# A change to a kernel

A Trainium2 kernel in raw Bass. Each change is traced through the code before it is run; then its result is given, and at the end why.

## The inputs

From the reference program:

~~~python
kernel_name = 'mk_adj_preln_d2_adj_r2_9ce8bd'
~~~

The reference program's inputs, by name, type and shape:

~~~text
x: float32 [2048, 512]
adj: float32 [2048, 2048]
L1_gnn_adj_scaling_factor: float32 []
L1_gnn_weight: float32 [512, 512]
L1_gnn_wgt_alpha: float32 []
L1_gnn_act_alpha: float32 []
L1_gnn_act_alpha2: float32 []
~~~

## The kernel

This version passes the check below. Lines that stand in the diff are not repeated here, as marked.

~~~python
from contextlib import ExitStack
import concourse.bass as bass
from concourse import mybir
ALU = mybir.AluOpType
ACT = mybir.ActivationFunctionType
AX_X = mybir.AxisListType.X
F32 = mybir.dt.float32
F32R = mybir.dt.float32r
BF16 = mybir.dt.bfloat16
P = 128
GROUP = 4
RING = 2
STAGE = 4
LN_EPS = 1e-5
ACT_LEVELS = 15.0
WGT_LEVELS = 7.0
ROUND = 12582912.0
FREE = 1
TINY = 2.0 ** -100
def chain_plans(starts):
    plans = {"act": {}, "dve": {}, "pe": {}}
    for j, s in enumerate(starts):
        for eng, parts in (("dve", ((s, 0), (s + 1, 1), (s + 2, 2), (s + 6, 3))),
                           ("act", ((s, 0), (s + 1, 1), (s + 4, 2), (s + 6, 3))),
                           ("pe", ((s + 2, 2), (s + 4, 3)))):
            for k, part in parts:
                plans[eng].setdefault(k, []).append((j, part))
    return plans
def wait_for(eng, sem, value):
    if isinstance(value, int) and value <= 0:
        return
    eng.wait_ge(sem, value)
def gnn_layers_kernel(
    nc: bass.Bass,
    x: bass.AP,
    adj: bass.AP,
    weight: bass.AP,
    params: bass.AP,
    out: bass.AP,
):
    N, D = x.shape
    NB = N // P
    NG = NB // GROUP
    DC = D // P
    GC = GROUP * P
    STEPS = NG * NB
    assert N % (P * GROUP) == 0 and D == 512 and NB == NG * GROUP and DC == GROUP
    u_dram = nc.dram_tensor("u_scratch", [N, D], F32).ap()
    x1_dram = nc.dram_tensor("x1_scratch", [N, D], F32).ap()
    adj_rows = adj.rearrange("(k p) n -> p k n", p=P)
    x_rows = x.rearrange("(k p) d -> p k d", p=P)
    u_rows = u_dram.rearrange("(k p) d -> p k d", p=P)
    x1_rows = x1_dram.rearrange("(k p) d -> p k d", p=P)
    out_rows = out.rearrange("(k p) d -> p k d", p=P)
    w_rows = weight.rearrange("(c p) n -> p c n", p=P)
    plans = chain_plans([1, 4, 6, 9])
    last_plans = chain_plans([1, 3, 5, 7])
    LINKS_LAYERNORM = 6
    LINKS_CHAINS = 10 * GROUP
    with ExitStack() as ctx:
        def sb(name, shape, dt, where=ctx):
            return where.enter_context(nc.sbuf_tensor(name, shape, dt))
        def pb(name, shape, dt):
            return ctx.enter_context(nc.psum_tensor(name, shape, dt))
        def sem(name):
            return ctx.enter_context(nc.semaphore(name))
        adjT = sb("adjT", [P, NB, N], F32)
        with ExitStack() as left:
            vec = sb("vec", [P, NB, D], F32, left)
        sq_wide = sb("sq_wide", [P, NB, D], F32R)
        wq = sb("wq", [P, DC, D], BF16)
        ident16 = sb("ident16", [P, P], BF16)
        par = sb("par", [P, 4], F32)
        ipar = sb("ipar", [P, 4], F32)
        delta = sb("delta", [P, 4], F32)
        kappa = sb("kappa", [P, 1], F32)
        dinv = sb("dinv", [P, NB], F32)
        stats = sb("stats", [P, GROUP, 6], F32)
        mv = sb("mv", [P, GROUP, 2], F32)
        var_ = sb("var_", [P, NB], F32)
        root = sb("root", [P, NB], F32)
# ... lines 82 to 113 stand in the diff
        a_loaded = [sem(f"a_loaded{i}") for i in range(STAGE)]
        ident_made = sem("ident_made")
        ident_zeroed = sem("ident_zeroed")
        ones_made = sem("ones_made")
        a_rowsummed = sem("a_rowsummed")
        bank_filled = [sem(f"bank_filled{i}") for i in range(GROUP)]
        bank_drained = [sem(f"bank_drained{i}") for i in range(GROUP)]
        w_stat = sem("w_stat")
        w_total = sem("w_total")
        w_mean = sem("w_mean")
        var_made = sem("var_made")
# ... lines 125 to 130 stand in the diff
        b_loaded = [sem(f"b_loaded{i}") for i in range(STAGE)]
        b_formed = sem("b_formed")
        hi_made = sem("hi_made")
        lo_made = sem("lo_made")
        vhi_made = sem("vhi_made")
        vlo_made = sem("vlo_made")
        steps_done = sem("steps_done")
        acc_ready = sem("acc_ready")
        acc_drained = sem("acc_drained")
        u_made = sem("u_made")
        u_stored = sem("u_stored")
        u_loaded = [sem(f"u_loaded{i}") for i in range(NG)]
        xr_loaded = [sem(f"xr_loaded{i}") for i in range(GROUP)]
        x1_stored = [sem(f"x1_stored{i}") for i in range(GROUP)]
        x1_loaded = [sem(f"x1_loaded{i}") for i in range(GROUP)]
        out_stored = [sem(f"out_stored{i}") for i in range(GROUP)]
        h2_made = sem("h2_made")
        h2q_made = sem("h2q_made")
        h2qT_ready = sem("h2qT_ready")
# ... lines 150 to 168 stand in the diff
                    wait_for(sp, a_rowsummed, piece - STAGE + 1)
# ... lines 170 to 181 stand in the diff
                    wait_for(sp, lo_made, step(0, q, k) - STAGE + 1)
                    sp.dma_start(b_stage[:, k % STAGE, :],
                                 adj_rows[:, k, bass.ds(q * GC, GC)]).then_inc(b_loaded[k % STAGE], 16)
                    if k == 7 and not (isinstance(q, int) and q == 0):
                        store_u(q - 1)
            def store_u(q):
                sp.wait_ge(u_made, GROUP * (q + 1))
                sp.dma_start(u_rows[:, bass.ds(q * GROUP, GROUP), :], rows[:, :, :]).then_inc(u_stored, 16)
            load_b(0)
            with sp.Fori(1, NG) as q:
                load_b(q)
            for g in range(NG - 1):
                sp.wait_ge(vlo_made, step(0, NG - 1, GROUP * (g + 1)))
                sp.wait_ge(vhi_made, step(0, NG - 1, GROUP * (g + 1)))
                if g == 0:
                    sp.wait_ge(u_stored, 16 * (FREE + NG - 1))
                sp.dma_start(vec[:, g * GROUP:(g + 1) * GROUP, :],
                             u_rows[:, g * GROUP:(g + 1) * GROUP, :]).then_inc(u_loaded[g], 16)
            store_u(NG - 1)
            sp.wait_ge(u_stored, 16 * (FREE + NG))
            sp.wait_ge(vlo_made, STEPS)
            sp.wait_ge(vhi_made, STEPS)
            sp.dma_start(vec[:, NB - GROUP:NB, :], u_rows[:, NB - GROUP:NB, :]).then_inc(u_loaded[NG - 1], 16)
            for j in range(GROUP):
                sp.dma_start(rows[:, j, :], x_rows[:, j, :]).then_inc(xr_loaded[j], 16)
            def store_x1(q):
                for j in range(GROUP):
                    sp.wait_ge(acc_drained, GROUP * (NG + q) + j + 1)
                    sp.dma_start(x1_rows[:, bass.ds(q * GROUP + j, 1), :], rows[:, j:j + 1, :]
                                 ).then_inc(x1_stored[j], 16)
            with sp.Fori(1, NG) as q:
                store_x1(q - 1)
                for j in range(GROUP):
                    sp.wait_ge(sq_made, GROUP * (q - 1) + j + 1)
                    sp.dma_start(rows[:, j:j + 1, :], x_rows[:, bass.ds(q * GROUP + j, 1), :]
                                 ).then_inc(xr_loaded[j], 16)
            store_x1(NG - 1)
            for j in range(GROUP):
                sp.wait_ge(sq_made, GROUP * (NG - 1) + j + 1)
                sp.wait_ge(x1_stored[j], 16 * NG)
                sp.dma_start(rows[:, j, :], x1_rows[:, j, :]).then_inc(x1_loaded[j], 16)
            def store_out(q):
                for j in range(GROUP):
                    sp.wait_ge(acc_drained, GROUP * (2 * NG + q) + j + 1)
                    sp.dma_start(out_rows[:, bass.ds(q * GROUP + j, 1), :], rows[:, j:j + 1, :]
                                 ).then_inc(out_stored[j], 16)
            with sp.Fori(1, NG) as q:
                store_out(q - 1)
                for j in range(GROUP):
                    sp.wait_ge(out_stored[j], 16 * q)
                    sp.dma_start(rows[:, j:j + 1, :], x1_rows[:, bass.ds(q * GROUP + j, 1), :]
                                 ).then_inc(x1_loaded[j], 16)
            store_out(NG - 1)
            for j in range(GROUP):
                sp.wait_ge(out_stored[j], 16 * NG)
        @block.gpsimd
        def _(pool):
            nc.gpsimd.memset(ident32[:, :], 0.0).then_inc(ident_zeroed, 1)
            nc.gpsimd.memset(ident16[:, :], 0.0).then_inc(ident_zeroed, 1)
            nc.gpsimd.memset(ones[:, :], 1.0).then_inc(ones_made, 1)
            pool.wait_ge(ident_zeroed, 2)
            for m in (ident32, ident16):
                nc.gpsimd.affine_select(out=m[:, :], in_=m[:, :], compare_op=ALU.not_equal, fill=1.0,
                                        base=0, pattern=[[-1, P]], channel_multiplier=1
                                        ).then_inc(ident_made, 1)
            def split_low(phase, q):
                for k in range(NB):
                    n = step(phase, q, k)
                    pool.wait_ge(vhi_made, n + 1)
                    wait_for(pool, steps_done, n - RING + 1)
                    nc.gpsimd.tensor_tensor(vlo[:, k % RING, :], vec[:, k, :], vhi32[:, k % RING, :],
                                            ALU.subtract).then_inc(vlo_made, 1)
            for phase in range(2):
                split_low(phase, 0)
# ... lines 256 to 262 stand in the diff
        def _(act):
# ... lines 264 to 317 stand in the diff
                    nc.scalar.activation(rows[:, j, :], rows[:, j, :], ACT.Relu, bias=nbias[:, 0:1],
                                         scale=rs[:, 0:1]).then_inc(h2_made, 1)
                elif part == 2:
                    act.wait_ge(h2qT_ready, i + FREE + 1)
                    act.wait_ge(sup_ready, i + FREE)
                    nc.scalar.activation(h2qT[:, :, :], t16[:, 0:D].rearrange("p (c r) -> p c r", c=DC),
                                         ACT.Copy).then_inc(h2qT_made, 1)
                else:
                    act.wait_ge(sup_ready, i + FREE + 1)
                    nc.scalar.activation(rows[:, j, :], sup[:, :], ACT.Relu, scale=delta[:, 2:3]
# ... lines 328 to 334 stand in the diff
            with act.Fori(1, NG) as q:
                group(0, q, {})
            group(1, 0, {})
            with act.Fori(1, NG) as q:
                group(1, q, plans["act"], q - 1)
            group(2, 0, last_plans["act"], NG - 1)
            with act.Fori(1, NG) as q:
                group(2, q, {})
        @block.vector
        def _(dve):
            links = [0, 0]
            rounds = [0]
            def link(ins):
                links[1] += 1
                ins.then_inc(link_sem, 1)
                dve.wait_ge(link_sem, rounds[0] + links[0] + links[1])
            def links_close(times, per=None):
                assert per is None or links[1] == per, links
                links[0] += links[1] * times
                links[1] = 0
                rounds[0] = 0
            def rsqrt(width, requests):
                v, y, a = var_[:, 0:width], rs[:, 0:width], newton[:, 0:width]
                dve.wait_ge(root_made, requests)
                link(nc.vector.reciprocal(y, root[:, 0:width]))
                link(nc.vector.tensor_tensor(a, y, v, ALU.mult))
                link(nc.vector.tensor_tensor(a, a, y, ALU.mult))
                link(nc.vector.tensor_scalar(a, a, -0.5, 1.5, ALU.mult, ALU.add))
                link(nc.vector.tensor_tensor(y, y, a, ALU.mult))
            dve.wait_ge(params_loaded, 16)
            link(nc.vector.reciprocal(ipar[:, :], par[:, :]))
            link(nc.vector.tensor_scalar(delta[:, 0:1], par[:, 2:3], 1.0 / ACT_LEVELS, None, ALU.mult))
            link(nc.vector.tensor_scalar(delta[:, 1:2], par[:, 1:2], 1.0 / WGT_LEVELS, None, ALU.mult))
            link(nc.vector.tensor_tensor(delta[:, 2:3], delta[:, 0:1], delta[:, 1:2], ALU.mult))
# ... lines 369 to 419 stand in the diff
                phase0(rg)
            links_close(NG - 1, LINKS_LAYERNORM)
            for b in range(GROUP):
                dve.wait_ge(bank_drained[b], NG * NG)
            dve.wait_ge(a_rowsummed, NG * NG)
            link(nc.vector.tensor_reduce(out=rowsum[:, :], in_=rowpart[:, :, :].rearrange("p c b -> p b c"),
                                         op=ALU.add, axis=AX_X))
            link(nc.vector.tensor_reduce(out=colsum[:, :], in_=colpart[:, :].rearrange("p (c b) -> p b c", c=NG),
                                         op=ALU.add, axis=AX_X))
# ... lines 429 to 453 stand in the diff
                    dve.wait_ge(acc_ready, (GROUP - 1) * (phase * NG + q) + b + 1)
                else:
                    dve.wait_ge(steps_done, step(phase, q, NB))
            def drain(phase, q):
                for b in range(GROUP):
                    wait_bank(phase, q, b)
                    if phase == 0:
                        if b == 0:
                            dve.wait_ge(u_stored, 16 * (q + FREE))
                        nc.vector.scalar_tensor_tensor(
                            out=rows[:, b:b + 1, :], in0=acc[:, b:b + 1, :], scalar=0.5,
                            in1=vec[:, bass.ds(q * GROUP + b, 1), :],
                            op0=ALU.mult, op1=ALU.add).then_inc(acc_drained, 1)
                    elif phase == 1:
                        dve.wait_ge(xr_loaded[b], 16 * (q + 1))
                        nc.vector.tensor_tensor(rows[:, b, :], rows[:, b, :], acc[:, b, :], ALU.add
                                                ).then_inc(acc_drained, 1)
                    else:
                        dve.wait_ge(x1_loaded[b], 16 * (q + 1))
                        nc.vector.scalar_tensor_tensor(
                            out=rows[:, b, :], in0=acc[:, b, :], scalar=kappa[:, 0:1], in1=rows[:, b, :],
                            op0=ALU.mult, op1=ALU.add).then_inc(acc_drained, 1)
            def scale_u(q):
                for b in range(GROUP):
                    dve.wait_ge(acc_drained, GROUP * q + b + 1)
                    nc.vector.tensor_scalar(rows[:, b, :], rows[:, b, :], dinv[:, bass.ds(q * GROUP + b, 1)],
                                            None, ALU.mult).then_inc(u_made, 1)
            def quantise(tile, inverse, result):
                link(nc.vector.tensor_scalar(tile, tile, inverse, 1.0, ALU.mult, ALU.min))
                link(nc.vector.tensor_scalar(tile, tile, ACT_LEVELS, ROUND, ALU.mult, ALU.add))
                return nc.vector.tensor_scalar(result, tile, -ROUND, None, ALU.add)
            def chain(g, j, part):
                i = g * GROUP + j
                if part == 0:
                    dve.wait_ge(acc_drained, NG * GROUP + i + 1)
                    nc.vector.bn_stats(out=stats[:, 0, :], in_=rows[:, j, :])
                    dve.drain()
                    link(nc.vector.bn_aggr(out=mv[:, 0, :], in_=stats[:, 0, :]))
# ... lines 492 to 498 stand in the diff
                elif part == 2:
                    dve.wait_ge(h2_made, i + 1)
                    dve.wait_ge(h2qT_ready, i + FREE)
                    quantise(rows[:, j, :], ipar[:, 2:3], h2q[:, :]).then_inc(h2q_made, 1)
                else:
                    dve.wait_ge(sup_made, i + FREE + 1)
                    quantise(rows[:, j:j + 1, :], ipar[:, 3:4], sq[:, bass.ds(i, 1), :]
                             ).then_inc(sq_made, 1)
            def group(phase, q, drained, plan, g=None):
                if not isinstance(q, int):
                    rounds[0] = (q - 1) * LINKS_CHAINS
                for k in range(0, NB, 2):
                    if phase == 0:
                        form_b(q, k)
                        form_b(q, k + 1)
                    split_low(phase, q, k)
                    if k == 0 and drained:
                        drain(*drained)
# ... lines 517 to 527 stand in the diff
            links_close(1, 0)
            with dve.Fori(1, NG) as q:
                group(1, q, (1, q - 1), plans["dve"], q - 1)
            links_close(NG - 1, LINKS_CHAINS)
            group(2, 0, (1, NG - 1), last_plans["dve"], NG - 1)
            links_close(1, LINKS_CHAINS)
            with dve.Fori(1, NG) as q:
                group(2, q, (2, q - 1), {})
            drain(2, NG - 1)
        @block.tensor
        def _(pe):
# ... lines 539 to 550 stand in the diff
                    pe.wait_ge(a_loaded[cg], 16 * (rg + 1))
                    for kk in range(GROUP):
                        wait_for(pe, bank_drained[kk], piece)
                        for r in range(GROUP):
                            ins = nc.tensor.transpose(bank[kk][:, r * P:(r + 1) * P],
                                                      a_stage[:, cg, r, kk * P:(kk + 1) * P], ident32[:, :])
                        ins.then_inc(bank_filled[kk], 1)
            phase0(0)
            with pe.Fori(1, NG) as rg:
# ... lines 560 to 584 stand in the diff
                    elif last:
                        ins.then_inc(acc_ready, 1)
            def chain(i, part):
                if part == 2:
                    pe.wait_ge(h2q_made, i + 1)
                    pe.wait_ge(h2qT_made, i + FREE)
                    for c in range(DC):
                        ins = nc.tensor.transpose(t16[:, c * P:(c + 1) * P], h2q[:, c * P:(c + 1) * P],
                                                  ident16[:, :])
                    ins.then_inc(h2qT_ready, 1)
                elif part == 3:
                    pe.wait_ge(h2qT_made, i + FREE + 1)
                    pe.wait_ge(sup_made, i + FREE)
                    for c in range(DC):
                        ins = nc.tensor.matmul(sup[:, :], h2qT[:, c, :], wq[:, c, :],
                                               start=c == 0, stop=c == DC - 1)
                    ins.then_inc(sup_ready, 1)
# ... lines 602 to 613 stand in the diff
            group(2, 0, last_plans["pe"], NG - 1)
            with pe.Fori(1, NG) as q:
                group(2, q, {})
_OUTS = [((2048, 512), "float32")]
def kernel(**inputs):
    import numpy as _np
    import concourse.bacc as _bacc
    from concourse import mybir as _mybir
    from concourse.bass_utils import run_bass_kernel_spmd as _run
    def scalar(name):
        return _np.asarray(inputs[name]).reshape(1, 1)
    params = _np.ascontiguousarray(_np.broadcast_to(_np.concatenate(
        [scalar("L1_gnn_adj_scaling_factor"), scalar("L1_gnn_wgt_alpha"), scalar("L1_gnn_act_alpha"),
         scalar("L1_gnn_act_alpha2")], axis=1), (P, 4)))
    given = {"x": inputs["x"], "adj": inputs["adj"], "weight": inputs["L1_gnn_weight"], "params": params}
    nc = _bacc.Bacc("TRN2", target_bir_lowering=False, num_devices=1)
    arrays, args = {}, []
    for name, a in given.items():
        a = _np.ascontiguousarray(a)
        arrays[f"in_{name}_dram"] = a
        args.append(nc.dram_tensor(f"in_{name}_dram", a.shape, _mybir.dt.from_np(a.dtype), kind="ExternalInput").ap())
    for i, (shape, dtype) in enumerate(_OUTS):
        dt = _mybir.dt.from_np(_np.dtype(dtype))
        args.append(nc.dram_tensor(f"out_{i}_dram", shape, dt, kind="ExternalOutput").ap())
    gnn_layers_kernel(nc, *args)
    r = _run(nc, [arrays], core_ids=[0])
    return r.results[0]["out_0_dram"]
~~~

## The check

Each version is built for the chip and then run in the instruction-level simulator with its race detector on. The run must end, and the outputs must be finite and agree with the reference within bounds. A version can fail by a data race, a semaphore race, a deadlock, NaN or inf, wrong values, a read of memory that it has not written, or a refusal by the build. The simulator fills memory that was never written with NaN and refuses most reads of bytes that still belong to an earlier tile.

## Change 1, to the kernel above

~~~diff
--- before.py
+++ after.py
@@ -82,32 +82,41 @@
         rs = sb("rs", [P, NB], F32)
         newton = sb("newton", [P, NB], F32)
         nbias = sb("nbias", [P, GROUP], F32)
+        ones = sb("ones", [P, P], F32)
+        wst = sb("wst", [P, 2 * DC + 2], F32)
         with ExitStack() as early:
             a_stage = sb("a_stage", [P, STAGE, GROUP, GC], F32, early)
-            w_sb = sb("w_sb", [P, DC, D], F32, early)
             ident32 = sb("ident32", [P, P], F32, early)
-            ones = sb("ones", [P, P], F32, early)
             rowpart = sb("rowpart", [P, NG, NB], F32, early)
             colpart = sb("colpart", [P, NG * NB], F32, early)
             rowsum = sb("rowsum", [P, NB], F32, early)
             colsum = sb("colsum", [P, NB], F32, early)
             deg = sb("deg", [P, NB], F32, early)
-            wst = sb("wst", [P, 8], F32, early)
-        hi = sb("hi", [P, RING, GC], F32R)
-        lo = sb("lo", [P, RING, GC], F32R)
-        vhi = sb("vhi", [P, RING, D], F32R)
-        vlo = sb("vlo", [P, RING, D], F32R)
+        halves = sb("halves", [P, 4 * RING, D], F32R)
+        hi, lo, vhi, vlo = (halves[:, i * RING:(i + 1) * RING, :] for i in range(4))
+        hi_wide, lo_wide = (halves[:, i * 2 * RING:(i + 1) * 2 * RING, :] for i in range(2))
         rows = sb("rows", [P, GROUP, D], F32)
         h2q = sb("h2q", [P, D], BF16)
         h2qT = sb("h2qT", [P, DC, P], BF16)
         with ExitStack() as first:
             b_stage = sb("b_stage", [P, STAGE, GC], F32, first)
+            w_sb = sb("w_sb", [P, DC, D], F32, first)
         sq = sb("sq", [P, NB, D], BF16)
         acc = pb("acc", [P, GROUP, D], F32)
         bank = [pb(f"bank{i}", [P, GC], F32) for i in range(GROUP)]
         sup = bank[0]
         t16 = bank[1][:, :].bitcast(BF16)
-        hi32, vhi32 = hi[:].bitcast(F32), vhi[:].bitcast(F32)
+        vhi32 = vhi.bitcast(F32)
+        def step(phase, q, k):
+            return phase * STEPS + q * NB + k
+        def slots(phase, q, k):
+            n = step(phase, q, k)
+            if phase < 2:
+                return hi[:, k % RING, :], lo[:, k % RING, :], n - RING + 1
+            free = n - 2 * RING + 1
+            if isinstance(q, int):
+                free = max(free, min(n - RING + 1, 2 * STEPS))
+            return hi_wide[:, k % (2 * RING), :], lo_wide[:, k % (2 * RING), :], free
         params_loaded = sem("params_loaded")
         w_loaded = sem("w_loaded")
         x_loaded = sem("x_loaded")
@@ -125,6 +134,7 @@
         root_made = sem("root_made")
         norm_made = sem("norm_made")
         h_made = sem("h_made")
+        dinv_made = sem("dinv_made")
         g_made = sem("g_made")
         wq_made = sem("wq_made")
         link_sem = sem("link_sem")
@@ -150,19 +160,15 @@
         h2qT_made = sem("h2qT_made")
         sup_ready = sem("sup_ready")
         sup_made = sem("sup_made")
+        sq_widened_act = sem("sq_widened_act")
         sq_widened = sem("sq_widened")
         sq_made = sem("sq_made")
-        def step(phase, q, k):
-            return phase * STEPS + q * NB + k
+        root_degree, root_weights, root_block = NG + 1, NG + 2, NG + 3
         block = ctx.enter_context(nc.Block())
         @block.sync
         def _(sp):
             sp.sem_inc(u_stored, FREE * 16)
             def load_adj(rg):
-                if not isinstance(rg, int):
-                    sp.wait_ge(x_loaded, 16 * rg)
-                sp.dma_start(vec[:, bass.ds(rg * GROUP, GROUP), :],
-                             x_rows[:, bass.ds(rg * GROUP, GROUP), :]).then_inc(x_loaded, 16)
                 for cg in range(NG):
                     piece = rg * NG + cg
                     wait_for(sp, bank_filled[GROUP - 1], piece - STAGE + 1)
@@ -170,12 +176,16 @@
                     sp.dma_start(a_stage[:, cg, :, :],
                                  adj_rows[:, bass.ds(rg * GROUP, GROUP), cg * GC:(cg + 1) * GC]
                                  ).then_inc(a_loaded[cg], 16)
+                if not isinstance(rg, int):
+                    sp.wait_ge(x_loaded, 16 * rg)
+                sp.dma_start(vec[:, bass.ds(rg * GROUP, GROUP), :],
+                             x_rows[:, bass.ds(rg * GROUP, GROUP), :]).then_inc(x_loaded, 16)
             load_adj(0)
             with sp.Fori(1, NG) as rg:
                 load_adj(rg)
+            sp.dma_start(w_sb[:, :, :], w_rows).then_inc(w_loaded, 16)
             sp.wait_ge(bank_filled[GROUP - 1], NG * NG)
             sp.wait_ge(a_rowsummed, NG * NG)
-            sp.wait_ge(wq_made, 1)
             def load_b(q):
                 for k in range(NB):
                     wait_for(sp, hi_made, step(0, q, k) - STAGE + 1)
@@ -256,7 +266,7 @@
                 with pool.Fori(1, NG) as q:
                     split_low(phase, q)
             pool.wait_ge(vhi_made, 2 * STEPS)
-            for k in range(NB):
+            for k in range(NB // 2, NB):
                 pool.wait_ge(sq_made, k + 1)
                 nc.gpsimd.tensor_copy(sq_wide[:, k, :], sq[:, k, :]).then_inc(sq_widened, 1)
         @block.scalar
@@ -264,54 +274,71 @@
             act.sem_inc(h2qT_made, FREE)
             act.sem_inc(sup_made, FREE)
             act.dma_start(par[:, :], params[:, :]).then_inc(params_loaded, 16)
-            act.dma_start(w_sb[:, :, :], w_rows).then_inc(w_loaded, 16)
-            act.wait_ge(w_loaded, 16)
-            nc.scalar.activation(acc[:, :, :], w_sb[:, :, :], ACT.Copy, accum_out=wst[:, 0:1]
-                                 ).then_inc(w_stat, 1)
-            act.wait_ge(w_mean, 1)
-            nc.scalar.activation(acc[:, :, :], w_sb[:, :, :], ACT.Square, bias=wst[:, 2:3],
-                                 accum_out=wst[:, 1:2]).then_inc(w_stat, 1)
             def take_root(count, width):
                 act.wait_ge(var_made, count)
                 nc.scalar.activation(root[:, 0:width], var_[:, 0:width], ACT.Sqrt).then_inc(root_made, 1)
-            take_root(1, 1)
             def phase0(rg):
-                take_root(rg + 2, GROUP)
+                for cg in range(NG):
+                    for kk in range(GROUP):
+                        kb = cg * GROUP + kk
+                        act.wait_ge(bank_filled[kk], rg * NG + cg + 1)
+                        nc.scalar.activation(adjT[:, kb, bass.ds(rg * GC, GC)], bank[kk][:, :], ACT.Copy,
+                                             accum_out=colpart[:, bass.ds(rg * NB + kb, 1)]
+                                             ).then_inc(bank_drained[kk], 1)
+                take_root(rg + 1, GROUP)
                 act.wait_ge(norm_made, rg + 1)
                 for j in range(GROUP):
                     tile = vec[:, bass.ds(rg * GROUP + j, 1), :]
                     nc.scalar.activation(tile, tile, ACT.Relu, bias=nbias[:, j:j + 1],
                                          scale=rs[:, j:j + 1]).then_inc(h_made, 1)
-                for cg in range(NG):
-                    for kk in (0, 2):
-                        kb = cg * GROUP + kk
-                        act.wait_ge(bank_filled[kk], rg * NG + cg + 1)
-                        nc.scalar.activation(adjT[:, kb, bass.ds(rg * GC, GC)], bank[kk][:, :], ACT.Copy,
-                                             accum_out=colpart[:, bass.ds(rg * NB + kb, 1)]
-                                             ).then_inc(bank_drained[kk], 1)
             phase0(0)
             with act.Fori(1, NG) as rg:
                 phase0(rg)
-            take_root(NG + 2, NB)
+            take_root(root_degree, NB)
+            act.wait_ge(dinv_made, 1)
             def split_high(phase, q, k):
                 n = step(phase, q, k)
-                wait_for(act, steps_done, n - RING + 1)
+                hi_slot, _, free = slots(phase, q, k)
+                static = isinstance(q, int)
+                if phase == 0 and static:
+                    nc.scalar.activation(vec[:, k, :], vec[:, k, :], ACT.Copy, scale=dinv[:, k:k + 1]
+                                         ).then_inc(g_made, 1)
+                wait_for(act, steps_done, free)
+                if phase < 2:
+                    if phase == 0 and static:
+                        act.wait_ge(g_made, k + 1)
+                    if phase == 1 and static and k % GROUP == 0:
+                        act.wait_ge(u_loaded[k // GROUP], 16)
+                    nc.scalar.activation(vhi[:, k % RING, :], vec[:, k, :], ACT.Copy).then_inc(vhi_made, 1)
                 if phase == 0:
                     act.wait_ge(b_formed, n + 1)
                     piece = b_stage[:, k % STAGE, :]
                 else:
                     piece = adjT[:, k, bass.ds(q * GC, GC)]
-                nc.scalar.activation(hi[:, k % RING, :], piece, ACT.Copy).then_inc(hi_made, 1)
-                if phase < 2:
-                    if phase == 0 and isinstance(q, int):
-                        act.wait_ge(g_made, k + 1)
-                    if phase == 1 and isinstance(q, int) and k % GROUP == 0:
-                        act.wait_ge(u_loaded[k // GROUP], 16)
-                    nc.scalar.activation(vhi[:, k % RING, :], vec[:, k, :], ACT.Copy).then_inc(vhi_made, 1)
+                nc.scalar.activation(hi_slot, piece, ACT.Copy).then_inc(hi_made, 1)
+            def weight_sums(k):
+                if 2 <= k < 2 + DC:
+                    if k == 2:
+                        act.wait_ge(w_loaded, 16)
+                    nc.scalar.activation(bank[3][:, :], w_sb[:, k - 2, :], ACT.Copy,
+                                         accum_out=wst[:, k - 2:k - 1]).then_inc(w_stat, 1)
+                elif 8 <= k < 8 + DC:
+                    if k == 8:
+                        act.wait_ge(w_mean, 1)
+                    nc.scalar.activation(bank[3][:, :], w_sb[:, k - 8, :], ACT.Square,
+                                         bias=wst[:, 2 * DC:2 * DC + 1],
+                                         accum_out=wst[:, DC + k - 8:DC + k - 7]).then_inc(w_stat, 1)
+                elif k == 13:
+                    take_root(root_weights, 1)
+            def widen(k):
+                if k == 0:
+                    act.wait_ge(vlo_made, 2 * STEPS)
+                act.wait_ge(sq_made, k + 1)
+                nc.scalar.activation(sq_wide[:, k, :], sq[:, k, :], ACT.Copy).then_inc(sq_widened_act, 1)
             def chain(g, j, part):
                 i = g * GROUP + j
                 if part == 0:
-                    take_root(NG + 3 + i, 1)
+                    take_root(root_block + i, 1)
                 elif part == 1:
                     act.wait_ge(norm_made, NG + 1 + i)
                     act.wait_ge(x1_stored[j], 16 * (g + 1))
@@ -328,7 +355,11 @@
                                          ).then_inc(sup_made, 1)
             def group(phase, q, plan, g=None):
                 for k in range(NB):
+                    if phase == 2 and isinstance(q, int) and k < NB // 2:
+                        widen(k)
                     split_high(phase, q, k)
+                    if phase == 0 and isinstance(q, int):
+                        weight_sums(k)
                     for j, part in plan.get(k, ()):
                         chain(g, j, part)
             group(0, 0, {})
@@ -369,51 +400,30 @@
             link(nc.vector.tensor_scalar(delta[:, 3:4], par[:, 3:4], 1.0 / ACT_LEVELS, None, ALU.mult))
             link(nc.vector.tensor_tensor(kappa[:, :], par[:, 0:1], ipar[:, 0:1], ALU.mult))
             link(nc.vector.tensor_tensor(kappa[:, :], kappa[:, :], delta[:, 3:4], ALU.mult))
-            dve.wait_ge(w_total, 1)
-            nc.vector.tensor_scalar(wst[:, 2:3], bank[0][:, 0:1], -1.0 / (D * D), None, ALU.mult
-                                    ).then_inc(w_mean, 1)
-            dve.wait_ge(w_total, 2)
-            nc.vector.tensor_scalar(var_[:, 0:1], bank[0][:, 1:2], 1.0 / (D * D - 1), None, ALU.mult
-                                    ).then_inc(var_made, 1)
-            dve.wait_ge(var_made, 1)
-            rsqrt(1, 1)
-            wf = w_sb[:, :, :]
-            link(nc.vector.tensor_scalar(wf, wf, wst[:, 2:3], rs[:, 0:1], ALU.add, ALU.mult))
-            link(nc.vector.tensor_scalar(wf, wf, ipar[:, 1:2], 1.0, ALU.mult, ALU.min))
-            link(nc.vector.tensor_scalar(wf, wf, -1.0, WGT_LEVELS, ALU.max, ALU.mult))
-            nc.vector.tensor_scalar(wq[:, :, :], wf, ROUND, -ROUND, ALU.add, ALU.add).then_inc(wq_made, 1)
             links_close(1)
             def phase0(rg):
+                for cg in range(NG):
+                    dve.wait_ge(a_loaded[cg], 16 * (rg + 1))
+                    nc.vector.tensor_reduce(out=rowpart[:, cg, bass.ds(rg * GROUP, GROUP)],
+                                            in_=a_stage[:, cg, :, :], op=ALU.add, axis=AX_X
+                                            ).then_inc(a_rowsummed, 1)
                 dve.wait_ge(x_loaded, 16 * (rg + 1))
                 if not isinstance(rg, int):
                     rounds[0] = (rg - 1) * LINKS_LAYERNORM
                     dve.wait_ge(h_made, GROUP * rg)
                 for j in range(GROUP):
-                    ins = nc.vector.bn_stats(out=stats[:, j, :], in_=vec[:, bass.ds(rg * GROUP + j, 1), :]
-                                             .rearrange("p a d -> p (a d)"))
+                    nc.vector.bn_stats(out=stats[:, j, :], in_=vec[:, bass.ds(rg * GROUP + j, 1), :]
+                                       .rearrange("p a d -> p (a d)"))
                 dve.drain()
                 for j in range(GROUP):
                     ins = nc.vector.bn_aggr(out=mv[:, j, :], in_=stats[:, j, :])
                 link(ins)
                 nc.vector.tensor_scalar(var_[:, 0:GROUP], mv[:, :, 1], LN_EPS, None, ALU.add
                                         ).then_inc(var_made, 1)
-                rsqrt(GROUP, rg + 2)
+                rsqrt(GROUP, rg + 1)
                 nc.vector.scalar_tensor_tensor(out=nbias[:, :], in0=mv[:, :, 0], scalar=-1.0,
                                                in1=rs[:, 0:GROUP],
                                                op0=ALU.mult, op1=ALU.mult).then_inc(norm_made, 1)
-                for cg in range(NG):
-                    piece = rg * NG + cg
-                    dve.wait_ge(a_loaded[cg], 16 * (rg + 1))
-                    nc.vector.tensor_reduce(out=rowpart[:, cg, bass.ds(rg * GROUP, GROUP)],
-                                            in_=a_stage[:, cg, :, :], op=ALU.add, axis=AX_X
-                                            ).then_inc(a_rowsummed, 1)
-                    for kk in (1, 3):
-                        kb = cg * GROUP + kk
-                        dve.wait_ge(bank_filled[kk], piece + 1)
-                        nc.vector.tensor_scalar(adjT[:, kb, bass.ds(rg * GC, GC)], bank[kk][:, :], 1.0, None,
-                                                ALU.mult, ALU.add,
-                                                accum_out=colpart[:, bass.ds(rg * NB + kb, 1)]
-                                                ).then_inc(bank_drained[kk], 1)
             phase0(0)
             links_close(1, LINKS_LAYERNORM)
             with dve.Fori(1, NG) as rg:
@@ -429,25 +439,40 @@
             link(nc.vector.tensor_tensor(deg[:, :], rowsum[:, :], colsum[:, :], ALU.add))
             link(nc.vector.tensor_scalar(deg[:, :], deg[:, :], 0.5, 1.0, ALU.mult, ALU.add))
             nc.vector.tensor_scalar(var_[:, :], deg[:, :], TINY, None, ALU.max).then_inc(var_made, 1)
-            dve.wait_ge(var_made, NG + 2)
-            rsqrt(NB, NG + 2)
-            link(nc.vector.scalar_tensor_tensor(out=dinv[:, :], in0=deg[:, :], scalar=0.0, in1=rs[:, :],
-                                                op0=ALU.is_gt, op1=ALU.mult))
-            dve.wait_ge(h_made, NB)
-            for k in range(NB):
-                nc.vector.tensor_scalar(vec[:, k, :], vec[:, k, :], dinv[:, k:k + 1], None, ALU.mult
-                                        ).then_inc(g_made, 1)
+            rsqrt(NB, root_degree)
+            nc.vector.scalar_tensor_tensor(out=dinv[:, :], in0=deg[:, :], scalar=0.0, in1=rs[:, :],
+                                           op0=ALU.is_gt, op1=ALU.mult).then_inc(dinv_made, 1)
             links_close(1)
+            def weights(k):
+                mean, total, wf = wst[:, 2 * DC:2 * DC + 1], wst[:, 2 * DC + 1:2 * DC + 2], w_sb[:, :, :]
+                if k == 7:
+                    dve.wait_ge(w_total, 1)
+                    link(nc.vector.tensor_reduce(out=total, in_=bank[0][:, 0:DC], op=ALU.add, axis=AX_X))
+                    nc.vector.tensor_scalar(mean, total, -1.0 / (D * D), None, ALU.mult
+                                            ).then_inc(w_mean, 1)
+                elif k == 13:
+                    dve.wait_ge(w_total, 2)
+                    link(nc.vector.tensor_reduce(out=total, in_=bank[0][:, DC:2 * DC], op=ALU.add, axis=AX_X))
+                    nc.vector.tensor_scalar(var_[:, 0:1], total, 1.0 / (D * D - 1), None, ALU.mult
+                                            ).then_inc(var_made, 1)
+                elif k == 14:
+                    rsqrt(1, root_weights)
+                    link(nc.vector.tensor_scalar(wf, wf, mean, rs[:, 0:1], ALU.add, ALU.mult))
+                    link(nc.vector.tensor_scalar(wf, wf, ipar[:, 1:2], 1.0, ALU.mult, ALU.min))
+                elif k == 15:
+                    link(nc.vector.tensor_scalar(wf, wf, -1.0, WGT_LEVELS, ALU.max, ALU.mult))
+                    nc.vector.tensor_scalar(wq[:, :, :], wf, ROUND, -ROUND, ALU.add, ALU.add
+                                            ).then_inc(wq_made, 1)
             def form_b(q, k):
                 dve.wait_ge(b_loaded[k % STAGE], 16 * (q * (NB // STAGE) + k // STAGE + 1))
                 nc.vector.tensor_tensor(b_stage[:, k % STAGE, :], b_stage[:, k % STAGE, :],
                                         adjT[:, k, bass.ds(q * GC, GC)], ALU.add).then_inc(b_formed, 1)
             def split_low(phase, q, k):
-                n = step(phase, q, k)
+                hi_slot, lo_slot, free = slots(phase, q, k)
                 piece = b_stage[:, k % STAGE, :] if phase == 0 else adjT[:, k, bass.ds(q * GC, GC)]
-                dve.wait_ge(hi_made, n + 1)
-                wait_for(dve, steps_done, n - RING + 1)
-                nc.vector.tensor_tensor(lo[:, k % RING, :], piece, hi32[:, k % RING, :], ALU.subtract
+                dve.wait_ge(hi_made, step(phase, q, k) + 1)
+                wait_for(dve, steps_done, free)
+                nc.vector.tensor_tensor(lo_slot, piece, hi_slot.bitcast(F32), ALU.subtract
                                         ).then_inc(lo_made, 1)
             def wait_bank(phase, q, b):
                 if b < GROUP - 1:
@@ -492,7 +517,7 @@
                     nc.vector.tensor_scalar(var_[:, 0:1], mv[:, 0, 1:2], LN_EPS, None, ALU.add
                                             ).then_inc(var_made, 1)
                 elif part == 1:
-                    rsqrt(1, NG + 3 + i)
+                    rsqrt(1, root_block + i)
                     nc.vector.scalar_tensor_tensor(out=nbias[:, 0:1], in0=mv[:, 0, 0:1], scalar=-1.0,
                                                    in1=rs[:, 0:1], op0=ALU.mult, op1=ALU.mult
                                                    ).then_inc(norm_made, 1)
@@ -517,11 +542,15 @@
                     for j, part in plan.get(k, ()):
                         chain(g, j, part)
                     split_low(phase, q, k + 1)
+                    if phase == 0 and isinstance(q, int):
+                        weights(k)
+                        weights(k + 1)
                     if k == 0 and drained and drained[0] == 0:
                         scale_u(drained[1])
                     for j, part in plan.get(k + 1, ()):
                         chain(g, j, part)
             group(0, 0, None, {})
+            links_close(1)
             with dve.Fori(1, NG) as q:
                 group(0, q, (0, q - 1), {})
             group(1, 0, (0, NG - 1), {})
@@ -539,12 +568,7 @@
             pe.sem_inc(h2qT_ready, FREE)
             pe.sem_inc(sup_ready, FREE)
             pe.wait_ge(ones_made, 1)
-            for s in range(2):
-                pe.wait_ge(w_stat, s + 1)
-                nc.tensor.matmul(bank[0][:, s:s + 1], ones[:, :], wst[:, s:s + 1], start=True, stop=True
-                                 ).then_inc(w_total, 1)
             pe.wait_ge(ident_made, 2)
-            pe.wait_ge(var_made, 1)
             def phase0(rg):
                 for cg in range(NG):
                     piece = rg * NG + cg
@@ -560,25 +584,28 @@
                 phase0(rg)
             def mm_step(phase, q, k):
                 n = step(phase, q, k)
-                s = k % RING
+                hi_slot, lo_slot, _ = slots(phase, q, k)
                 pe.wait_ge(hi_made, n + 1)
                 if phase < 2:
                     pe.wait_ge(vhi_made, n + 1)
                     pe.wait_ge(vlo_made, n + 1)
-                    moving = vhi[:, s, :]
+                    moving = vhi[:, k % RING, :]
                 else:
                     if isinstance(q, int):
-                        pe.wait_ge(sq_widened, k + 1)
+                        if k < NB // 2:
+                            pe.wait_ge(sq_widened_act, k + 1)
+                        else:
+                            pe.wait_ge(sq_widened, k - NB // 2 + 1)
                     moving = sq_wide[:, k, :]
                 pe.wait_ge(lo_made, n + 1)
                 first, last = k == 0, k == NB - 1
                 for b in range(GROUP):
-                    hi_b, lo_b = hi[:, s, b * P:(b + 1) * P], lo[:, s, b * P:(b + 1) * P]
+                    hi_b, lo_b = hi_slot[:, b * P:(b + 1) * P], lo_slot[:, b * P:(b + 1) * P]
                     if first:
                         wait_for(pe, acc_drained, GROUP * (phase * NG + q - 1) + b + 1)
                     nc.tensor.matmul(acc[:, b, :], hi_b, moving, start=first, stop=False)
                     if phase < 2:
-                        nc.tensor.matmul(acc[:, b, :], hi_b, vlo[:, s, :], start=False, stop=False)
+                        nc.tensor.matmul(acc[:, b, :], hi_b, vlo[:, k % RING, :], start=False, stop=False)
                     ins = nc.tensor.matmul(acc[:, b, :], lo_b, moving, start=False, stop=last)
                     if b == GROUP - 1:
                         ins.then_inc(steps_done, 1)
@@ -602,12 +629,19 @@
             def group(phase, q, plan, g=None):
                 for k in range(NB):
                     mm_step(phase, q, k)
+                    if phase == 0 and isinstance(q, int) and k in (5, 11):
+                        total_weights(1 + k // 6)
                     for j, part in plan.get(k, ()):
                         chain(g * GROUP + j, part)
-            pe.wait_ge(wq_made, 1)
+            def total_weights(count):
+                cols = slice((count - 1) * DC, count * DC)
+                pe.wait_ge(w_stat, count * DC)
+                nc.tensor.matmul(bank[0][:, cols], ones[:, :], wst[:, cols], start=True, stop=True
+                                 ).then_inc(w_total, 1)
             group(0, 0, {})
             with pe.Fori(1, NG) as q:
                 group(0, q, {})
+            pe.wait_ge(wq_made, 1)
             group(1, 0, {})
             with pe.Fori(1, NG) as q:
                 group(1, q, plans["pe"], q - 1)
~~~

### Trace

1. Hunk by hunk.
- Allocation: `ones` and `wst` leave `early`; `w_sb` moves from `early` to `first`, after `b_stage`; `hi`, `lo`, `vhi`, `vlo` become views of `halves`; `slots` gives phase 2 four-deep rings.
- Semaphores: `dinv_made` and `sq_widened_act` added; root counts renamed.
- SP: x loads follow the adjacency loads, the `w_sb` load joins SP, and `sp.wait_ge(wq_made, 1)` goes.
- Pool: widens only blocks 8 to 15.
- ACT: weight sums move into `group(0, 0)` and write `bank[3]`; all bank drains are on ACT; the scaling by `dinv` moves here; `widen` takes blocks 0 to 7.
- DVE: weight statistics become `weights(k)`; row sums lead phase 0; the degree tail ends in `dinv_made`.
- PE: `total_weights` runs at k = 5 and 11 into `bank[0]`; the `wq_made` wait moves later; phase 2 uses wide slots.

2. Space. In bytes per partition: `adjT` 131072, `sq_wide` 32768, `wq` 4096, `ident16` 256, the small tiles 516 (608 if each is padded to 32), `ones` 512, `wst` 40 (64 padded). That is 169260, or 169376 padded. The late region is `halves` 16384, `rows` 8192, `h2q` 1024, `h2qT` 1024, then `sq` 16384, or 43008. The total is at most 212384, against 224 KiB less 16 KiB, about 208 KiB. It fits, narrowly.

3. Aliasing. Leaving `with ExitStack() as early:` returns its bytes, so offsets run from the same base for both regions. Early: `a_stage` 0–32768, `ident32` 32768–33280, `rowpart` 33280–33536, `colpart` 33536–33792, `rowsum` 33792–33856, `colsum` to 33920, `deg` to 33984. Late: `halves` 0–16384, `rows` to 24576, `h2q` to 25600, `h2qT` to 26624, `b_stage` 26624–34816, `w_sb` 34816–43008. Before the change `w_sb` was at 32768–40960, so `b_stage` met only `a_stage` and `w_sb`.

4. Is the new `w_sb` load safe without a wait? Its first byte, 34816, lies past the end of early, 33984. It closes by address. Later, `sq` covers it, but `sq` is written by DVE chains in phase 1 and in phase 2's first group, after `wq_made` is produced earlier on DVE and after PE has taken `pe.wait_ge(wq_made, 1)` ahead of `group(1, 0, {})`.

5. Is `b_stage` still safe? Slot 3 is 32768–34816. It now covers `ident32`, `rowpart`, `colpart`, `rowsum`, `colsum` and `deg`. SP's waits before `load_b(0)` are `sp.wait_ge(bank_filled[GROUP - 1], NG * NG)` and `sp.wait_ge(a_rowsummed, NG * NG)`, with values 4·4... where N = 2048 gives NB = 16 and NG = 4.

6. Correction to the count in step 5: `NG * NG` is 16, one per piece, which matches 4 row groups of 4 column groups. Inside `load_b(0)`, k = 0, 1, 2, 3 ask for `hi_made` and `lo_made` of at least -3, -2, -1, 0, and `wait_for` returns at once for each. So the DMA into slot 3 is issued once bank 3's sixteenth fill and the sixteenth row sum have completed.

7. Who still uses those bytes then? Once made, `ident32` is read only by PE transposes; the last of them carries the sixteenth `bank_filled[3]` increment, and the Trainium skill's tensor-engine page says matmuls complete in program order. That part closes.

`rowpart` does not. After its sixteenth `a_rowsummed` increment, DVE still waits for x, runs the last layer norm, waits for the four banks, and only then issues `nc.vector.tensor_reduce(out=rowsum[:, :], in_=rowpart[...]...)`. That read comes after SP's permission, and nothing makes SP wait for it.

`colpart` is worse. `bank_filled[3]` at 16 says that PE filled the bank, not that ACT drained it. ACT's last `accum_out=colpart[:, bass.ds(rg * NB + kb, 1)]` for kb = 15 can follow the DMA's issue, and DVE's `colsum` reduction reads it afterwards.

`rowsum`, `colsum` and `deg` are written and read by DVE up to the instruction that increments `dinv_made`. SP never waits on `dinv_made`. The first load that is held back is k = 4, whose `hi_made` wait of 1 comes after ACT's `act.wait_ge(dinv_made, 1)`; slot 3 at k = 3 is ungated.

8. Could some other edge order them? SP's last DMA of x and its DMA of `w_sb` are not waited for, and queue order gives none: the skill's DMA page says that a DMA is ordered only by waiting on a completion semaphore. The removed `wq_made` wait covered the old overlap with `w_sb`. In the new layout the overlap is with the degree tiles, and no wait replaced it. Two engines and a DMA touch the same SBUF bytes unordered; by content, the degrees would be computed from adjacency numbers.

9. Weight path. At k = 2 to 5 ACT sums into `wst`, with the copies written to `bank[3]`, drained earlier by ACT. PE takes `w_stat` 4 after step 5; DVE at k = 7 reads `bank[0]` after `w_total` 1; ACT at k = 8 waits for `w_mean`. PE takes `w_stat` 8 after step 11; DVE at k = 13 answers with `var_made` 6, which equals `root_weights`; ACT's root at k = 13 follows its own split of 13, which DVE needed first. No cycle. PE's second total writes `bank[0]` only after `w_mean`, hence after DVE's first read.

10. Phase 2 slots. At n = 128 free is max(125, min(127, 128)) = 127: `hi_wide` 0 is `hi` slot 0 and `lo_wide` 0 is `vhi` slot 0, last read by step 126. At k = 1, 128 covers step 127; at k = 2 and 3, 128 covers `lo` and `vlo`. At k = 4, free is 129, freeing slot 0. These close on `wait_for(dve, steps_done, free)` and its ACT twin.

11. Widening. `sq_wide` lies on `vec`; `widen(0)` waits for `vlo_made` 128, the last Pool reads of `vec`, and ACT's own reads gate those through `vhi_made`. By then 12 `sq` blocks come from phase 1's chains, so blocks 0 to 7 do not stall. PE's split wait, `k - NB // 2 + 1`, matches Pool's count from 1 to 8.

12. Weighing. The slot 3 load against `rowpart`, `colpart`, `rowsum`, `colsum` and `deg` is unordered on every schedule, because no wait exists in either direction. It occurs before any output, and corrupted degrees would be only its consequence. The forecast is a data race in SBUF, met at the first pass of `load_b(0)`; no other fault was found.

Verdict before the run: it fails with a data race (chance of passing: 5 in 100).

### Result

The version failed with a data race.

~~~text
RaceCondition: Single-core race (core 0)
WRITE(b_stage) without proper synchronization with prior op WRITE(colpart) which is Activation instruction #77, but this WRITE is only synchronized with Activation instructions through #76. The current op is SDMA packets on HWDGE queue of SP (qSPDynamicHW) engines 0,1,2,3,4,5,6,7,8,9,10,11,12,13,14,15 (#24 on engine 0).
Prior Instruction I-1094 : ACT Activation out=[dt.float32@adjT_set:R[Activation_tmp_1086][[32768, 128], [1, 512]], dt.float32@colpart_set:R[Activation_tmp_1092][[64, 128], [1, 1]]] in=[dt.float32@bank0_set:[[512, 128], [1, 512]], 0, 1, 0] func=ActivationFunctionType.Copy  update:S[bank_drained0]++1
Current Instruction I-121 :  SP DMACopy out=[dt.float32@b_stage_set+1536:[[2048, 128], [1, 512]]] in=[dt.float32@in_adj_dram_set+786432:[[2048, 128], [1, 512]]] queue=qSPDynamicHW mode=Copy oob_is_err=True cce_op=AluOpType.bypass single_packet=False ant_dge_precooked=True  update:S[b_loaded3]+=16
~~~

## Trying a fix

Step 7 found it: `b_stage_set+1536` is slot 3, `in_adj_dram_set+786432` is k = 3, and ACT #77, raising `bank_drained0`, writes `colpart`, while SP's waits reach only #76. SP needs `dinv_made` before that load alone; it closes all five degree tiles' accesses and leaves slots 0 to 2 early.

~~~diff
--- before.py
+++ after.py
@@ -191,4 +191,6 @@
                     wait_for(sp, hi_made, step(0, q, k) - STAGE + 1)
                     wait_for(sp, lo_made, step(0, q, k) - STAGE + 1)
+                    if isinstance(q, int) and k == STAGE - 1:
+                        sp.wait_ge(dinv_made, 1)
                     sp.dma_start(b_stage[:, k % STAGE, :],
                                  adj_rows[:, k, bass.ds(q * GC, GC)]).then_inc(b_loaded[k % STAGE], 16)
~~~

DVE takes `bank_drained` 16 on every bank, reduces `rowpart` and `colpart`, and raises `dinv_made` at its last read of `deg`. That orders slot 3's load. The x loads behind `dinv_made` are issued earlier on SP, so no cycle appears, and no byte is added. The remaining risk is a hidden fault, such as ACT's successive `weight_sums` writes to `bank[3]`; the `g_made` wait in `split_high` between them should cover them. Chance of passing: 84 in 100.

The patched version passed the check.

The run confirms that the wait on `dinv_made` closes the race and that neither a deadlock nor the feared fault on `bank[3]` shows; the patched version was not run on a chip. The patch cures the fault: it orders the one load that met the degree tiles behind their last use. It gives up that load's overlap with the degree computation and keeps the rest of the change.

## Why change 1 failed

The deciding rule comes from the code and the message: a DMA into reused bytes whose last user is another engine's compute instruction needs a wait that reaches that last user, and a filled bank does not show a drained one.

Before the change, `w_sb` and `ones` stood ahead of the degree tiles in `early`, so `b_stage` ended below those tiles; its slot 3 met `w_sb`, guarded by the `wq_made` wait.

A chip could be harmed: the degree reductions come after the layer norm and could read adjacency data (not run).

The trace in hindsight. The forecast was right. Steps 3 and 5 placed slot 3 over the degree tiles, and step 7 decided the case; these hold. The result settles `colpart`. The overlaps of `rowpart`, `rowsum`, `colsum` and `deg` were not reported, but follow from the same bytes, and the one added wait orders all five tiles. The space total of step 2 and the closings of steps 9 to 11 are consistent with the pass of the patched version, which leaves the allocation and those lines alone.

To carry over. When a buffer leaves a region whose bytes are reused, recompute the offset of every tile behind it, and check that each new overlap has a wait covering the last reader and writer, not merely the filling of the bank they drain.
